# A change to a kernel

A Trainium2 kernel in raw Bass. Each change is traced through the code before it is run; then its result is given, and at the end why.

## The inputs

From the reference program:

~~~python
kernel_name = 'mk_xattn_ffn_d2_seqx_r4_5a370c'
~~~

The reference program's inputs, by name, type and shape:

~~~text
x: float32 [32, 128, 256]
ctx_1024: float32 [32, 128, 256]
mask_BxS_bk1: bool [32, 128]
L0_ffn_w12: float32 [8, 1024, 256]
L0_ffn_w3: float32 [8, 256, 512]
L0_ffn_gate_w: float32 [8, 256]
L1_ffn_w1: float32 [1024, 256]
L1_ffn_b1: float32 [1024]
L1_ffn_w2: float32 [256, 1024]
L1_ffn_b2: float32 [256]
~~~

## The kernel

This version passes the check below. Parts that the changes do not touch are left out, as marked.

~~~python
from contextlib import ExitStack
import concourse.bass as bass
from concourse import mybir
ALU = mybir.AluOpType
ACT = mybir.ActivationFunctionType
DT = mybir.dt
F32, F32R, F16, BF16 = DT.float32, DT.float32r, DT.float16, DT.bfloat16
I32, U32, U8 = DT.int32, DT.uint32, DT.uint8
AX_X = mybir.AxisListType.X
P = 128
T = 32
D = 256
DC = D // P
E = 8
H = 512
HC = H // P
F = 1024
FC = F // P
Q = 4
NQ = T // Q
R = 2 * Q
NR = T // R
NB = 2 * T + E - 1
REGION = T * P + P
SPARE = E * REGION
Z_ROWS = SPARE + (E - 1) * P
ZP = 14
ZW = 2 * D + 8
# ... lines 29 to 35 stand in the diff
LN_EPS = 1e-5
RMS_EPS = 1e-6
QUANT_EPS = 1e-5
NEG_BIG = 1e9
Z_SCALE = 1024.0
ROUND = 1.5 * 2.0 ** 23
LOW_MID = 0x4600
ROUND_LOW = ROUND + LOW_MID
LOW_STEP = 256.0
LOW_OFFSET = 6.0
RSQRT_SEED = 0x5F3759DF
HUGE = 3e38
def after(eng, sem, count):
    if not (isinstance(count, int) and count <= 0):
        eng.wait_ge(sem, count)
def apart(eng, sem, count):
# ... lines 52 to 56 left out
class Chain:
    def __init__(self, eng, sem, start):
        self.eng, self.sem, self.start, self.n = eng, sem, start, 0
    def post(self, ins):
        ins.then_inc(self.sem, 1)
        self.n += 1
    def join(self):
        self.eng.wait_ge(self.sem, self.start + self.n)
    def link(self, ins):
        self.post(ins)
        self.join()
def advance(sequence, n):
    for _ in range(n):
        next(sequence, None)
def rsqrt_steps(dve, chain, y, v, u):
# ... lines 72 to 77 left out
    for _ in range(3):
# ... lines 79 to 82 left out
        chain.post(dve.scalar_tensor_tensor(out=u, in0=u, scalar=-0.5, in1=v, op0=ALU.mult, op1=ALU.mult))
        yield
        chain.join()
        chain.post(dve.scalar_tensor_tensor(out=y, in0=u, scalar=1.5, in1=y, op0=ALU.add, op1=ALU.mult))
        yield
RSQRT_N = 11
def moments(dve, chain, st, mean, var, a):
    chain.post(dve.tensor_tensor(mean, st[:, :, 1], st[:, :, 4], ALU.add))
    chain.post(dve.tensor_tensor(a, st[:, :, 1], st[:, :, 4], ALU.subtract))
# ... lines 92 to 99 left out
    chain.post(dve.scalar_tensor_tensor(out=var, in0=a, scalar=0.25, in1=var, op0=ALU.mult, op1=ALU.add))
# ... lines 101 to 108 left out
def build(nc, x, c_rows, c_turned, mask, w12, w3, gate, w1, b1, w2, b2, out):
# ... lines 110 to 114 left out
    with whole:
# ... lines 116 to 119 left out
        PS = whole.enter_context(nc.psum_tensor("banks", [P, 8, 512], F32))
# ... lines 121 to 141 left out
        with nc.Block() as block:
            @block.sync
            def _(sp):
# ... lines 145 to 147 left out
            def _(pool):
# ... lines 149 to 151 left out
            def _(act):
# ... lines 153 to 155 left out
            def _(pe):
# ... lines 157 to 159 left out
            def _(dve):
# ... lines 161 to 168 left out
def layer0(nc, sem, sbm, PS, X1, ident, ident16, rowmask, W12, W3H, W3L, w12_raw, wsc, blk_exp, blk_row,
# ... lines 170 to 182 left out
    with st:
        def sb(name, shape, dt=F32):
            return st.enter_context(nc.sbuf_tensor(name, shape, dt))
        cT = sb("c_T", [P, Q, DC * P])
        work = sb("work", [P, 7 * D + 2 * E])
        stt = sb("moments_in", [P, 2 * T, 6])
        msum, mdif, var, rst, tmp, nsc, nbi, unit = (sb(n, [P, 2 * T]) for n in (
            "mean_sums", "mean_gaps", "vars", "rstds", "tmps", "norm_scales", "norm_biases", "units"))
        ones = sb("ones", [P, P])
        tri = sb("tri", [P, P])
        a1 = sb("route_work1", [P, 8, E])
        a2 = sb("route_work2", [P, 8, E])
        a3 = sb("route_work3", [P, 8, E])
        a4 = sb("route_work4", [P, 8, E])
        ones16 = sb("ones16", [P, P], F16)
        lower16 = sb("lower16", [P, P], F16)
        gT = sb("gate_T", [P, DC, E])
        mf = sb("mask_in", [P, T], U8)
# ... lines 201 to 206 stand in the diff
        blk_j = sb("block_id", [P, NB])
        y, z, zT = (work[:, 2 * D * n:2 * D * (n + 1)].rearrange("p (u d) -> p u d", u=2) for n in range(3))
        sm = work[:, 6 * D:7 * D].rearrange("p (u s) -> p u s", u=2)
        zp = sb("z_parts", [P, ZP, ZW // 2], I32)
        ss = sb("square_sums", [P, 2 * E])
        tot = sb("total", [P, E])
        ti = sb("exponent", [P, E], I32)
        tj = sb("exponent_inv", [P, E], I32)
        winv = sb("w12_unscale", [P, E])
        LG = sb("logits", [P, 8, E])
        both = sb("both", [P, T, E], F16)
        m1, m2, c2 = (sb(n, [P, T]) for n in ("max1", "max2", "code2"))
        told = sb("told", [P, T, 4])
        c1 = told[:, :, 1]
        sizes = [E * T, NB * (E + 1), NB * (E + 1), NB, NB, E, E, E]
        over, hot, hot2, be, br, n_e, nblk, bend = (
# ... lines 223 to 227 left out
        c_in = [sem("c_in0"), sem("c_in1")]
        w12_in = [sem(f"w12_in{e}") for e in range(E)]
        w3_in0, w3_in = sem("w3_in0"), sem("w3_in")
        g_in, m_in = sem("gate_in"), sem("mask_in")
        ones_made, made, set_up = sem("ones_made"), sem("constants_made"), sem("set_up")
        x_stat, y_made, norms_made = sem("x_stat"), sem("y_made"), sem("norms_made")
        sc_made, sm_made, qp_made, x1_made, x1_stat = (sem(n) for n in (
            "scores_made", "scores_masked", "qproj_made", "x1_made", "x1_stat"))
        z_made, zh_made, zl_made, zt_made, zt_kept, lg_made = (sem(n) for n in (
            "z_made", "z_high_made", "z_low_made", "zt_made", "zt_kept", "logits_made"))
        picked, ranked, put, tables = sem("picked"), sem("ranked"), sem("places_put"), sem("block_tables")
        scattered = [sem(f"z_scattered{k}") for k in range(ZP)]
        zeros_made, tails = sem("zeros_made"), sem("tails_zeroed")
        exped, told_put = sem("gap_exped"), sem("told_put")
        squared, totalled, scaled = sem("w12_squared"), sem("w12_totalled"), sem("w12_scaled")
        w_high, w3_high, w_low = sem("w12_high"), sem("w3_high"), sem("w_low")
# ... lines 244 to 250 stand in the diff
                   (26, 32, 10, 16), (32, 32, 16, 22), (32, 32, 22, 28), (32, 32, 28, 32))
        batch_step = {1: 1, 2: 4, 3: 6, 4: 12, 5: 18, 6: 24, 7: 30, 8: 34}
        spans, col_x, col_z, batch_x, batch_z = [], {}, {}, {}, {}
        n = 0
        for b, (x0, x1, z0, z1) in enumerate(batches):
            lo = n
            for t in range(x0, x1):
                col_x[t], batch_x[t], n = n, b, n + 1
            for t in range(z0 or 0, z1 or 0):
                col_z[t], batch_z[t], n = n, b, n + 1
# ... lines 261 to 269 stand in the diff
            pieces.append(list(zip(cuts[:-1], cuts[1:])))
        pieces_done = [sum(len(p) for p in pieces[:r + 1]) for r in range(len(ROUTES))]
        route_of = {t: r for r, (t0, t1) in enumerate(ROUTES) for t in range(t0, t1)}
# ... lines 273 to 279 stand in the diff
            return raw_w12(W12, w12_raw, e)
        def part12(e, part):
            return part_w12(W12, e, part)
        if True:
            def sync0(sp):
                def load_x(g):
                    sp.dma_start(X1[:, Q * g:Q * g + Q, :], xd[:, Q * g:Q * g + Q, :]).then_inc(rows_in[g], 16)
                def load_c(h):
                    after(sp, sc_made, 2 * h - 2)
                    u = h % 2
                    sp.dma_start(cT[:, 2 * u:2 * u + 2, :], ctd[:, 2 * h:2 * h + 2, :]).then_inc(c_in[u], 16)
                def load_w12(e):
                    sp.dma_start(raw12(e), w12[:, e, :]).then_inc(w12_in[e], 16)
                def load_w3(e):
                    sp.dma_start(W3L[:, e, :, :].bitcast(F32), w3[:, e, :, :]).then_inc(w3_in if e else w3_in0, 16)
                sp.dma_start(gT[:, :, :], gate).then_inc(g_in, 16)
# ... lines 296 to 309 left out
                sp.dma_start(z_rows[SPARE:, :].rearrange("(n p) d -> p n d", p=P),
                             zeros.unsqueeze(1).broadcast_to([P, E - 1, ZW // 2])).then_inc(tails, 16)
                sp.wait_ge(tables, 2)
                _, tail = nc.values_load_multi_w_load_instructions(
                    tail_row[0:1, :], engines=(mybir.EngineType.SP,), min_val=0, max_val=SPARE - P,
# ... lines 315 to 320 left out
            def pool0(pool):
                pool.memset(ones[:, :], 1.0).then_inc(ones_made, 1)
                pool.memset(ident[:, :], 0.0).then_inc(ones_made, 1)
                pool.wait_ge(ones_made, 2)
                pool.affine_select(out=tri[:, :], in_=ones[:, :], compare_op=ALU.is_ge, fill=0.0,
                                   base=0, pattern=[[1, P]], channel_multiplier=-1).then_inc(made, 1)
                pool.affine_select(out=ident[:, :], in_=ident[:, :], compare_op=ALU.not_equal, fill=1.0,
                                   base=0, pattern=[[-1, P]], channel_multiplier=1).then_inc(made, 1)
                pool.wait_ge(made, 2)
                pool.tensor_copy(ident16[:, :], ident[:, :]).then_inc(made, 1)
                pool.tensor_copy(ones16[:, :], ones[:, :]).then_inc(made, 1)
                pool.affine_select(out=lower16[:, :], in_=ones[:, :], compare_op=ALU.is_gt, fill=0.0,
                                   base=0, pattern=[[1, P]], channel_multiplier=-1).then_inc(made, 1)
                def iota(ap, pattern, base):
                    pool.iota(ap, pattern, base=base, channel_multiplier=0,
                              allow_small_or_imprecise_dtypes=True).then_inc(made, 1)
# ... lines 337 to 342 stand in the diff
                pool.iota(told[:, :, 0], [[P, T]], base=PAD + T * P, channel_multiplier=1,
                          allow_small_or_imprecise_dtypes=True).then_inc(made, 1)
                pool.iota(spill[:, :], [[P, NB]], base=0, channel_multiplier=1,
                          allow_small_or_imprecise_dtypes=True).then_inc(made, 1)
                def scatter(t):
                    pool.wait_ge(put, PUT * (route_of[t] + 1))
                    pool.wait_ge(zl_made, t + 1)
                    pool.wait_ge(told_put, pieces_done[route_of[t]])
                    for k in range(2):
                        pool.indirect_dma_start(z_rows[:, :], bass.IndirectOffsetOnAxis(ap=put_at[:, t, k:k + 1], axis=0),
                                                zp[:, t % ZP, :], None).then_inc(scattered[t % ZP], 16)
                for t in range(T):
                    scatter(t)
                pool.wait_ge(w_high, PRE)
                pool.wait_ge(w_low, 3 * PRE)
                pool.sem_inc(w_ready, PRE)
# ... lines 359 to 364 left out
            def act0(act):
# ... lines 366 to 372 left out
                def high_w(e):
                    act.wait_ge(scaled, SCALE)
                    act.wait_ge(squared, 2 * E)
                    after(act, w_low, 3 * (e - 1) + 1 if e else 0)
                    a.activation(part12(e, 0), raw12(e), ACT.Copy, scale=wsc[:, e:e + 1]).then_inc(w_high, 1)
                    act.wait_ge(w3_in0, 16)
                    after(act, w3_in, 16 * (E - 1) if e else 0)
                    a.activation(W3H[:, e, :, :].rearrange("p c d -> p (c d)"),
                                 W3L[:, e, :, :].bitcast(F32).rearrange("p c d -> p (c d)"), ACT.Copy).then_inc(w3_high, 1)
                def make_y(t):
                    after(act, qp_made, t - 1)
                    act.wait_ge(norms_made, NORM * (batch_x[t] + 1))
# ... lines 385 to 387 left out
                def make_z(t):
                    after(act, zl_made, t - 1)
                    after(act, zt_made, t - 1)
                    act.wait_ge(norms_made, NORM * (batch_z[t] + 1))
                    c = col_z[t]
                    a.activation(z[:, t % 2, :], x_row(t), ACT.Identity, scale=nsc[:, c:c + 1],
                                 bias=nbi[:, c:c + 1]).then_inc(z_made, 1)
                def high_z(t):
                    after(act, scattered[t % ZP], 32 * (t // ZP))
                    act.wait_ge(z_made, t + 1)
                    a.activation(zp[:, t % ZP, 0:D // 2].bitcast(F16), z[:, t % 2, :], ACT.Copy).then_inc(zh_made, 1)
                def keep_zt(t):
                    after(act, lg_made, t - 1)
                    act.wait_ge(zt_made, t + 1)
                    a.activation(zT[:, t % 2, :], PS[:, 4 + t % 2, 0:D], ACT.Copy).then_inc(zt_kept, 1)
                def exp_gaps(r):
                    t0, t1 = ROUTES[r]
                    act.wait_ge(picked, PICK * (r + 1))
                    a.activation(told[:, t0:t1, 2], dl[:, t0:t1], ACT.Exp).then_inc(exped, 1)
                for s in range(STEPS):
                    if s - 6 in last_z:
# ... lines 409 to 423 stand in the diff
                    pe.wait_ge(c_in[t // 2 % 2], 16 * (t // 4) + 16)
                    bank = PS[:, t % 2, 0:P]
                    for c in range(DC):
                        chunk = cT[:, t % Q, c * P:(c + 1) * P]
                        pe.matmul(bank, chunk, chunk, start=(c == 0), stop=False)
                    pe.matmul(bank, ident16[:, :], ident16[:, :], start=False, stop=True).then_inc(sc_made, 1)
                def product(t):
                    after(pe, x1_made, t - 1)
                    pe.wait_ge(sm_made, t + 1)
                    pe.wait_ge(y_made, t + 1)
                    pe.matmul(PS[:, 2 + t % 2, 0:D], sm[:, t % 2, :], y[:, t % 2, :], start=True, stop=True)\
                        .then_inc(qp_made, 1)
                def turn_z(t):
                    after(pe, zt_kept, t - 1)
                    pe.wait_ge(z_made, t + 1)
                    for c in range(DC):
                        mm = pe.transpose(PS[:, 4 + t % 2, c * P:(c + 1) * P], z[:, t % 2, c * P:(c + 1) * P], ident[:, :])
                    mm.then_inc(zt_made, 1)
                def logits(t):
                    r = route_of[t]
                    t0 = ROUTES[r][0]
                    if t == t0 and r:
                        pe.wait_ge(picked, PICK * (r - 1) + 1)
                    pe.wait_ge(zt_kept, t + 1)
                    for c in range(DC):
                        mm = pe.matmul(PS[:, 6, (t - t0) * E:(t - t0 + 1) * E], zT[:, t % 2, c * P:(c + 1) * P],
                                       gT[:, c, :], start=(c == 0), stop=(c == DC - 1))
# ... lines 451 to 479 stand in the diff
                        pe.matmul(PS[:, 0, 0:2 * E], ones[:, :], ss[:, :], start=True, stop=True).then_inc(totalled, 1)
                    if s - 5 in last_z:
                        rank(last_z.index(s - 5))
            def dve0(dve):
                v = nc.vector
                def x_moments(t):
                    if t % Q == 0:
                        dve.wait_ge(rows_in[t // Q], 16)
                    v.bn_stats(stt[:, col_x[t], :], x_row(t)).then_inc(x_stat, 1)
                def mask_scores(t):
                    after(dve, qp_made, t - 1)
                    dve.wait_ge(sc_made, t + 1)
                    v.tensor_tensor(sm[:, t % 2, :], PS[:, t % 2, 0:P], tri[:, :], ALU.mult).then_inc(sm_made, 1)
                def add_product(t):
                    dve.wait_ge(qp_made, t + 1)
# ... lines 495 to 498 left out
                def norms(b):
                    lo, hi = spans[b]
# ... lines 501 to 505 left out
                    ch = Chain(dve, norms_made, NORM * b)
                    s_in = stt[:, lo:hi, :]
                    m, g, vr, r, u = (a[:, lo:hi] for a in (msum, mdif, var, rst, tmp))
                    ch.post(v.tensor_tensor(m, s_in[:, :, 1], s_in[:, :, 4], ALU.add))
                    ch.post(v.tensor_tensor(g, s_in[:, :, 1], s_in[:, :, 4], ALU.subtract))
# ... lines 511 to 547 left out
                    ch.post(v.tensor_tensor(nsc[:, lo:hi], r, unit[:, lo:hi], ALU.mult))
                    yield
                    ch.join()
                    ch.post(v.scalar_tensor_tensor(out=nbi[:, lo:hi], in0=m, scalar=-0.5, in1=nsc[:, lo:hi],
                                                   op0=ALU.mult, op1=ALU.mult))
                    assert ch.n == NORM
                def scale():
# ... lines 555 to 557 left out
                    ch.link(v.tensor_reduce(tot[:, :], sums, AX_X, ALU.add))
                    ch.link(v.tensor_scalar(ti[:, :], tot[:, :].bitcast(I32), 23, None, ALU.logical_shift_right))
                    ch.link(v.tensor_scalar(ti[:, :], ti[:, :], 1, None, ALU.add))
                    ch.link(v.tensor_scalar(ti[:, :], ti[:, :], 1, None, ALU.logical_shift_right))
                    ch.post(v.tensor_scalar(tj[:, :], ti[:, :], 39, None, ALU.add))
                    ch.link(v.tensor_scalar(ti[:, :], ti[:, :], -1, 205, ALU.mult, ALU.add))
                    ch.post(v.tensor_scalar(winv[:, :].bitcast(I32), tj[:, :], 23, None, ALU.logical_shift_left))
                    ch.link(v.tensor_scalar(wsc[:, :].bitcast(I32), ti[:, :], 23, None, ALU.logical_shift_left))
                    ch.link(v.tensor_copy(tot[:, :], wsc[:, :]))
                    assert ch.n == SCALE
                def low_z(t):
                    dve.wait_ge(zh_made, t + 1)
                    v.tensor_tensor(zp[:, t % ZP, D // 2:D].bitcast(F16), z[:, t % 2, :], zp[:, t % ZP, 0:D // 2].bitcast(F16), ALU.subtract)\
                        .then_inc(zl_made, 1)
                def low_w(e):
                    dve.wait_ge(w_high, e + 1)
                    after(dve, w_low, 3 * e - 1 if e else 0)
                    for half in range(2):
                        cols = slice(half * 2 * H, (half + 1) * 2 * H)
                        v.scalar_tensor_tensor(out=part12(e, 1)[:, cols], in0=raw12(e)[:, cols], scalar=wsc[:, e:e + 1],
                                               in1=part12(e, 0)[:, cols], op0=ALU.mult, op1=ALU.subtract).then_inc(w_low, 1)
                    dve.wait_ge(w3_high, e + 1)
                    v.tensor_tensor(W3L[:, e, :, :], W3L[:, e, :, :].bitcast(F32), W3H[:, e, :, :].bitcast(F32),
                                    ALU.subtract).then_inc(w_low, 1)
                def choose(r):
                    t0, t1 = ROUTES[r]
                    n = t1 - t0
                    tt = slice(t0, t1)
                    ch = Chain(dve, picked, PICK * r)
                    rev = rev_e[:, :].unsqueeze(1).broadcast_to([P, n, E])
                    def over_e(a):
                        return a[:, tt].unsqueeze(2).broadcast_to([P, n, E])
                    def pick(logits, top, code, one_hot):
                        ch.join()
                        ch.post(v.tensor_reduce(top[:, tt], logits, AX_X, ALU.max))
                        yield
                        ch.join()
                        ch.post(v.tensor_tensor(a1[:, 0:n, :], logits, over_e(top), ALU.is_equal))
# ... lines 596 to 604 left out
                        yield
                    dve.wait_ge(lg_made, t1)
                    ch.post(v.tensor_copy(LG[:, 0:n, :], PS[:, 6, 0:n * E].rearrange("p (t e) -> p t e", e=E)))
                    yield
                    yield from pick(LG[:, 0:n, :], m1, c1, first)
                    ch.join()
                    ch.post(v.scalar_tensor_tensor(out=a2[:, 0:n, :], in0=first[:, tt, :], scalar=-HUGE,
                                                   in1=LG[:, 0:n, :], op0=ALU.mult, op1=ALU.add))
                    yield
                    yield from pick(a2[:, 0:n, :], m2, c2, second)
                    ch.join()
                    ch.post(v.tensor_tensor(both[:, tt, :], first[:, tt, :], second[:, tt, :], ALU.add))
                    ch.post(v.tensor_tensor(dl[:, tt], m2[:, tt], m1[:, tt], ALU.subtract))
                    assert ch.n == PICK
                def put_down(r):
                    t0, t1 = ROUTES[r]
# ... lines 621 to 634 stand in the diff
                        slots = slice(p0 % ZP, p0 % ZP + p1 - p0)
# ... lines 636 to 644 stand in the diff
                    ch.link(v.tensor_tensor_scan(bend, ones[:, 0:E], nblk, 0.0, ALU.mult, ALU.add))
                    ch.post(v.tensor_tensor(shift[:, 0:E], nblk, bend, ALU.subtract))
                    ch.link(v.tensor_scalar(shift[:, E:E + 1], bend[:, E - 1:E], -1.0, None, ALU.mult))
                    ch.post(v.scalar_tensor_tensor(out=shift[:, :], in0=shift[:, :], scalar=float(P), in1=exp_base[:, :],
                                                   op0=ALU.mult, op1=ALU.add))
                    ch.link(v.tensor_tensor(hot[:, :, 0:E], blk_j[:, :].unsqueeze(2).broadcast_to([P, NB, E]),
                                            bend.unsqueeze(1).broadcast_to([P, NB, E]), ALU.is_ge))
                    ch.link(v.tensor_reduce(be, hot[:, :, 0:E], AX_X, ALU.add))
                    ch.post(v.tensor_scalar(blk_exp[:, :], be, float(E - 1), None, ALU.min))
                    ch.post(v.tensor_scalar(blk_code[:, :], be, -1.0, float(E), ALU.mult, ALU.add))
                    ch.link(v.tensor_tensor(hot, exp_e[:, :].unsqueeze(1).broadcast_to([P, NB, E + 1]),
                                            be.unsqueeze(2).broadcast_to([P, NB, E + 1]), ALU.is_equal))
                    ch.link(v.tensor_tensor(hot2, hot, shift[:, :].unsqueeze(1).broadcast_to([P, NB, E + 1]), ALU.mult))
                    ch.link(v.tensor_reduce(br, hot2, AX_X, ALU.add))
                    ch.link(v.scalar_tensor_tensor(out=blk_row[:, :], in0=blk_j[:, :], scalar=float(P), in1=br,
                                                   op0=ALU.mult, op1=ALU.add))
                    ch.link(v.tensor_tensor(hot2[:, :, 0:E], hot[:, :, 0:E],
                                            winv[:, :].unsqueeze(1).broadcast_to([P, NB, E]), ALU.mult))
                    ch.link(v.tensor_reduce(blk_inv[:, :], hot2[:, :, 0:E], AX_X, ALU.add))
                    assert ch.n == TABLES
                v.memset(unit[:, :], 0.375).then_inc(set_up, 1)
                dve.wait_ge(set_up, 1)
                for b, (x0, x1, z0, z1) in enumerate(batches):
                    if z1:
                        v.memset(unit[:, col_z[z0]:col_z[z1 - 1] + 1], 0.375 * Z_SCALE).then_inc(set_up, 1)
                dve.wait_ge(g_in, 16)
                v.tensor_scalar(gT[:, :, :], gT[:, :, :], 1.0 / Z_SCALE, None, ALU.mult).then_inc(set_up, 1)
                dve.wait_ge(m_in, 16)
                v.tensor_scalar(rowmask[:, :], mf[:, :], -NEG_BIG, NEG_BIG, ALU.mult, ALU.add).then_inc(set_up, 1)
                dve.wait_ge(set_up, SET_UP)
# ... lines 675 to 681 stand in the diff
                        norm_links = norms([b for b in batch_step if batch_step[b] == s][0])
                    if s - 6 in last_z:
                        put_down(last_z.index(s - 6))
                    if s - 3 in last_z:
# ... lines 686 to 716 stand in the diff
            return st.enter_context(nc.sbuf_tensor(name, shape, dt))
        win = sb("w12_of_block", [P, 2, 2, DC, 2 * H], F16)
        zturn = sb("z_turned", [P, ZB, 2 * DC, P], F16)
        s = sb("silu_T", [P, H])
        g = sb("hidden_T", [P, H])
        gh = sb("hidden_T_high", [P, 2, H], F32R)
        gl = sb("hidden_T_low", [P, 2, H], F32R)
        ye = sb("expert_out", [P, 2, D])
        z_in = [sem(f"z_turned{n}") for n in range(ZB)]
        ye_out = [sem("ye_out0"), sem("ye_out1")]
        h1_made, h2_made, s_made, g_made = (sem("moe_" + n) for n in ("h1", "h2", "silu", "hidden"))
        win_made = sem("moe_w12_of_block")
        gh_made, gl_made, yo_made, ye_made = (sem("moe_" + n) for n in ("hidden_high", "hidden_low", "y", "ye"))
        told_got, weighed = sem("told_got"), sem("rows_weighed")
        staged, moved_out = rows_in, scattered
        stage = w12_raw[:, :].rearrange("p (n d) -> p n d", d=D)
# ... lines 733 to 735 left out
        def block_values(eng, table, j, most):
            _, found = nc.values_load_multi_w_load_instructions(
# ... lines 738 to 740 left out
        if True:
            def sync1(sp):
# ... lines 743 to 763 left out
                for j in range(NB):
# ... lines 765 to 773 left out
                    if j >= FETCH0:
                        for _ in range(3):
# ... lines 776 to 780 left out
            def pool1(pool):
                def prepare(e):
                    ch = Chain(pool, w_steps, 20 * (e - PRE))
                    raw = raw_w12(W12, w12_raw, e)
                    high, low = (part_w12(W12, e, part) for part in range(2))
                    for n in range(4):
                        cols = slice(n * H, (n + 1) * H)
                        ch.link(pool.tensor_tensor(raw[:, cols], raw[:, cols], wsc[:, e:e + 1].broadcast_to([P, H]), ALU.mult))
                        ch.link(pool.tensor_copy(high[:, cols], raw[:, cols]))
                        ch.link(pool.tensor_tensor(low[:, cols], raw[:, cols], high[:, cols], ALU.subtract))
                    for c in range(HC):
                        ch.link(pool.tensor_copy(W3H[:, e, c, :], W3L[:, e, c, :].bitcast(F32)))
                        ch.link(pool.tensor_tensor(W3L[:, e, c, :], W3L[:, e, c, :].bitcast(F32),
                                                   W3H[:, e, c, :].bitcast(F32), ALU.subtract))
# ... lines 795 to 806 left out
                for e in range(PRE, E):
# ... lines 808 to 813 left out
            def pe1(pe):
# ... lines 815 to 820 left out
                def up(j, u):
                    for half, made in ((0, h1_made), (1, h2_made)):
                        for hc in range(HC):
                            at = half * H + hc * P
                            n = 0
                            for c in range(DC):
                                for zp, wp in ((0, 0), (1, 0), (0, 1)):
                                    k = zp * DC + c
                                    mm = pe.matmul(PS[:, 1 + half + 2 * u, hc * P:(hc + 1) * P],
# ... lines 830 to 832 left out
                        mm.then_inc(made, 1)
                def down(j, u, e):
# ... lines 835 to 837 left out
                    for c in range(HC):
                        for gg, w in ((gh, W3L), (gh, W3H), (gl, W3H)):
                            mm = pe.matmul(PS[:, 6 + u, 0:D], gg[:, u, c * P:(c + 1) * P],
# ... lines 841 to 845 left out
                    mm.then_inc(yo_made, 1)
# ... lines 847 to 850 left out
                pe.wait_ge(picked, PICK * len(ROUTES))
                pe.wait_ge(w3_high, PRE)
                pe.wait_ge(w_low, 3 * PRE)
# ... lines 854 to 893 left out
            def dve1(dve):
# ... lines 895 to 908 left out
                def rest_g(j, u):
                    after(dve, yo_made, j - 1)
                    dve.wait_ge(gh_made, j + 1)
                    v.tensor_tensor(gl[:, u, :], g[:, :], gh[:, u, :].bitcast(F32), ALU.subtract).then_inc(gl_made, 1)
                def weigh(b):
# ... lines 914 to 918 left out
                    ch.link(v.tensor_scalar(share[:, 0:n], told_in[:, cols, 2], 1.0, None, ALU.add))
# ... lines 920 to 922 left out
                    ch.link(v.tensor_tensor(hit[:, 0:n], hit[:, 0:n], told_in[:, cols, 2], ALU.max))
                    ch.post(v.tensor_tensor(dest[:, cols], aim[:, 0:n], spill[:, cols], ALU.max))
                    ch.link(v.tensor_tensor(weight[:, cols], hit[:, 0:n], share[:, 0:n], ALU.mult))
# ... lines 926 to 929 left out
                dve.wait_ge(w_low, 3 * PRE)
# ... lines 931 to 962 left out
def layer1(nc, sem, PS, X1, ident, ident16, rowmask, token_rows, cd, ctd, b1, b1_rows, b2, w1, w2, od, steps_done):
    st = ExitStack()
    with st:
        def sb(name, shape, dt=F32):
            return st.enter_context(nc.sbuf_tensor(name, shape, dt))
# ... lines 968 to 1011 left out
        NORMS = ((0, Q), (Q, R)) + tuple((t, t + R) for t in range(R, T, R))
        norm_of = [[t0 <= t < t1 for t0, t1 in NORMS].index(True) for t in range(T)]
        taken_at = {s: [t for t in ((R + s, R + Q + s) if s < Q else (R + Q + s,)) if t < T] for s in range(T)}
        summed = [(t, n) for t0 in (0, Q) for n in range(2) for t in range(t0, t0 + Q)]
        summed += [(t, n) for s in range(T) for n in range(2) for t in taken_at[s]]
        sums_done = {tn: i + 1 for i, tn in enumerate(summed)}
        d = sb("x_centred", [P, R, D])
        xb = sb("x_plus_b2", [P, R, D])
        t1 = sb("x_rounded", [P, Q, D])
# ... lines 1021 to 1042 left out
        NORMED = tuple((t, t + R) for t in range(0, T, R))
        L1, L2 = 7, 5 + RSQRT_N
        LATE = 9
        XT, BT, YS = 7, 6, (5, 0)
# ... lines 1047 to 1052 left out
        if True:
# ... lines 1054 to 1097 left out
            def gpsimd(pool):
# ... lines 1099 to 1108 left out
                def centre(t):
                    after(pool, t1_made, t - (R - 1))
                    pool.wait_ge(fnorms, 2 + NORM_N * [t0 <= t < t1 for t0, t1 in NORMED].index(True))
                    pool.tensor_tensor(d[:, t % R, :], X1[:, t, :], fmean[:, t:t + 1].broadcast_to([P, D]), ALU.subtract)\
                        .then_inc(d_made, 1)
                def round_x(t):
# ... lines 1115 to 1117 left out
                    pool.tensor_scalar(t1[:, t % Q, :], d[:, t % R, :], k1[:, t % R:t % R + 1], ROUND_LOW, ALU.mult, ALU.add)\
# ... lines 1119 to 1222 left out
            def tensor(pe):
                pe.wait_ge(steps_done, E + 1)
                def turn(i, k):
                    after(pe, qt_kept, R * i + (k - 1))
                    pe.wait_ge(q_made, R * i + (k + 1))
                    for c in range(DC):
                        mm = pe.transpose(PS[:, k % 2, c * P:(c + 1) * P], qs[:, k, c * P:(c + 1) * P], ident[:, :])
                    mm.then_inc(qt_made, 1)
                def scores(i, k):
# ... lines 1232 to 1234 left out
                    for c in range(DC):
                        mm = pe.matmul(PS[:, 2, 0:P], qT[:, k % 2, c * P:(c + 1) * P],
                                       cTs[:, k, c * P:(c + 1) * P], start=(c == 0), stop=(c == DC - 1))
                    mm.then_inc(sc_made, 1)
# ... lines 1239 to 1260 left out
                def mid_sums():
                    pe.wait_ge(w_sign, 2)
                    pe.wait_ge(scales_made, 4)
                    for c in range(FC):
                        mm = pe.matmul(PS[0:2, 6, 0:D], low_sel[:, :], w2q[:, c, :], start=(c == 0), stop=(c == FC - 1))
                    mm.then_inc(w_mid, 1)
# ... lines 1267 to 1270 left out
                def turn_x(t):
                    after(pe, xt_kept, t)
                    pe.wait_ge(t1_made, t + 1)
                    for c in range(DC):
                        mm = pe.transpose(PS[:, XT, 0:P].bitcast(F16)[:, c * P:(c + 1) * P],
                                          low_half(t1[:, t % Q, c * P:(c + 1) * P]), ident16[:, :])
                    mm.then_inc(xt_made, 1)
                def turn_b(b):
                    pe.wait_ge(links1, L1 * (b + 1))
                    after(pe, bt_kept, b)
                    for n in range(Q):
                        mm = pe.transpose(PS[0:3, BT, n * P:(n + 1) * P], ial3[:, n, :].bitcast(F32), ident[:, :])
                    mm.then_inc(bt_made, 1)
                def up(t):
# ... lines 1285 to 1292 left out
                    for half in range(2):
                        mm = pe.matmul(PS[:, 1 + half, :], ialT[:, t // Q % 2, (t % Q) * P:(t % Q + 1) * P],
                                       b3[:, half * 512:(half + 1) * 512], start=False, stop=True)
                    mm.then_inc(h_made, 1)
                def turn_h(t):
# ... lines 1298 to 1302 left out
                    for c in range(FC):
                        mm = pe.transpose(PS[:, 3 + t % 2, :].bitcast(F16)[:, c * P:(c + 1) * P],
                                          low_half(t2[:, t % Q, c * P:(c + 1) * P]), ident16[:, :])
                    mm.then_inc(ht_made, 1)
                def down(t):
                    after(pe, fin_made, t - 1)
                    pe.wait_ge(ht_kept, t + 1)
                    bank = PS[:, YS[t % 2], 0:D]
                    pe.matmul(bank, one16[0:2, :], w2mid[0:2, :], start=True, stop=False)
                    for c in range(FC):
                        mm = pe.matmul(bank, hT[:, t % 2, c * P:(c + 1) * P], w2q[:, c, :], start=False, stop=(c == FC - 1))
                    mm.then_inc(y_made, 1)
# ... lines 1315 to 1331 left out
            def vector(dve):
# ... lines 1333 to 1341 left out
                def norms(b):
# ... lines 1343 to 1350 left out
                    ch.post(v.tensor_tensor(g, s_in[:, :, 1], s_in[:, :, 4], ALU.subtract))
# ... lines 1352 to 1408 left out
                def group(i):
                    for k in range(R):
# ... lines 1411 to 1414 left out
                        for t in taken_at.get(s, ()):
                            sum_own(t, 0)
                        advance(chain, 2)
                        advance(f, 1)
                        at_tile(add_out, i, k, 4)
                        advance(chain, 2)
                        advance(f, 1)
                        for t in taken_at.get(s, ()):
                            sum_own(t, 1)
                        at_tile(invert, i, k, 3)
                        advance(chain, 1)
                        advance(f, 1)
                        at_tile(moments_x3, i, k, 5)
                        for t in taken_at.get(s, ()):
                            moments_x(t)
                        advance(chain, 1 if CHAIN_AT.get(s + 1) == CHAIN_AT.get(s) else LINKS)
                        advance(f, 1 if FFN_AT.get(s + 1) == FFN_AT.get(s) else NORM_N)
# ... lines 1432 to 1439 left out
                        if T <= s < T + Q:
                            advance(first_x, 2)
                def b1_parts():
# ... lines 1443 to 1445 left out
                    v.tensor_tensor(bhl[:, 1, :], b1c[:, :], bhl[:, 0, :].bitcast(F32), ALU.subtract).then_inc(b3_made, 1)
# ... lines 1447 to 1453 left out
                CHAIN_AT = {s: b + 1 for s, b in CHAIN_AT.items()}
                FFN_AT = {s: n for n, s0 in enumerate((15, 23, 31)) for s in range(s0, s0 + 5)}
                coming = [norms(b) for b in range(len(NORMS))]
                for t0 in (0, Q):
                    for n in range(2):
                        for t in range(t0, t0 + Q):
                            sum_own(t, n)
                    for t in range(t0, t0 + Q):
                        moments_x(t)
                    if t0 == 0:
                        advance(coming[0], LINKS)
                        b1_parts()
                def ffn_norms(t0, t1, before):
                    cols = slice(t0, t1)
                    ch = Chain(dve, fnorms, before)
                    m, vr, y, u = (a[:, cols] for a in (fmean, fvar, frst, ftmp))
                    dve.wait_ge(x3_stat, t1)
# ... lines 1471 to 1473 left out
                    ch.post(v.tensor_tensor(u, st3[:, cols, 1], st3[:, cols, 4], ALU.subtract))
# ... lines 1475 to 1493 left out
                def scale_x(b):
# ... lines 1495 to 1515 left out
                    ch.post(v.tensor_copy(ial3[:, :, 0:2], ial[:, :].unsqueeze(2).broadcast_to([P, Q, 2])))
                    yield
                    ch.join()
                    ch.post(v.tensor_tensor(ial3[:, :, 2], ial[:, :], ial3[:, :, 0].bitcast(F32), ALU.subtract))
# ... lines 1520 to 1559 left out
                normed = [ffn_norms(t0, t1, NORM_N * n) for n, (t0, t1) in enumerate(NORMED)]
# ... lines 1561 to 1566 left out
                for s in range(T + LATE):
                    if s % Q == 0 and s + Q < T:
                        advance(chain_x, L1)
# ... lines 1570 to 1572 left out
                    advance(chain_x, 1)
                    for t in ([s - 5] if 0 <= s - 5 < T - Q else range(T - Q, T) if s == T + 1 else ()):
                        round_h(t)
                    advance(normed[3], 2 if s < 12 else NORM_N)
                    advance(chain_x, 1)
                    advance(chain_h, 1)
                    if 0 <= s - 1 < T:
                        largest_h(s - 1)
                    advance(chain_x, 1)
                    advance(chain_h, 1)
                    if s % Q == 0 and 0 < s <= T:
                        advance(chain_h, L2)
                        chain_h = scale_h(s // Q - 1)
                        advance(chain_h, 1)
                    advance(chain_x, 1)
                    advance(chain_h, 1)
                    if 0 <= s - 8 < T:
                        finish(s - 8)
                    advance(chain_x, 1)
                    advance(chain_h, 1)
# ... lines 1593 to 1598 left out
def kernel(x, ctx_1024, mask_BxS_bk1, L0_ffn_w12, L0_ffn_w3, L0_ffn_gate_w, L1_ffn_w1, L1_ffn_b1, L1_ffn_w2, L1_ffn_b2):
# ... lines 1600 to 1619 left out
    for name, a in laid.items():
# ... lines 1621 to 1627 left out
~~~

## The check

Each version is built for the chip and then run in the instruction-level simulator with its race detector on. The run must end, and the outputs must be finite and agree with the reference within bounds. A version can fail by a data race, a semaphore race, a deadlock, NaN or inf, wrong values, a read of memory that it has not written, or a refusal by the build. The simulator fills memory that was never written with NaN and refuses most reads of bytes that still belong to an earlier tile. The race detector takes semaphore waits and drains, with what follows from them, as order. Queue order serves between TensorE's matmuls and transposes, except in the row-tile case below; on another engine it does not order a compute instruction's write after an earlier compute instruction's read, whatever the distance. It also counts as data races, when nothing orders them, two engines on one PSUM bank and 32-partition quadrant, reads included; two matmuls from different row tiles of one tiling mode into one bank and quadrant; and two Pool instructions in which different Q7 cores both read or both write the same 16 partitions, the cores being counted from each operand's start partition. A wait on an engine's compute instruction covers its earlier compute instructions. Most reads of SBUF or PSUM bytes last written under another tensor's name are refused, padding included.

## Change 1, to the kernel above

~~~diff
--- before.py
+++ after.py
@@ -29,7 +29,7 @@
 PAD = NB * P
 TOKENS = PAD + 2 * T * P
 DIRECT = 22
-PRE = 5
+PRE = 2
 WEIGH = 7
 ZB = 4
 READ = 8
@@ -201,6 +201,7 @@
         rev_e = sb("rev_expert", [P, E])
         exp_e = sb("expert_id", [P, E + 1])
         exp_base = sb("region_row", [P, E + 1])
+        next_row = sb("next_rows", [P, 2, E])
         put_at = sb("places_in_regions", [P, T, 2], U32)
         tail_row = sb("tail_row", [P, E], I32)
         edge_t = sb("edges", [P, T])
@@ -244,7 +245,7 @@
         SCALE = 9
         SET_UP = 9
         NORM = 17
-        PICK, PUT = 14, 6
+        PICK, PUT = 14, 7
         TABLES = 18
         TAILS = 16 * (E + 1)
         batches = ((0, 4, None, None), (4, 8, None, None), (8, 16, None, None), (16, 20, 0, 4), (20, 26, 4, 10),
@@ -261,9 +262,11 @@
             spans.append((lo, n))
         x_stat_step = {0: (4, 8), 1: (8, 10), 2: (10, 13), 3: (13, 16), 4: (16, 18), 5: (18, 20)}
         x_stat_step.update({t - 14: (t, t + 1) for t in range(20, T)})
-        z_step = {t: t + 7 if t < 4 else t + 9 for t in range(T)}
-        z_tile = {s: t for t, s in z_step.items()}
-        ROUTES = tuple((t, t + Q) for t in range(0, T, Q))
+        z_step = {t: t + 7 if t < 4 else t + 9 for t in range(T - 9)}
+        z_step.update({T - 9 + n: T + n // 2 for n in range(4)})
+        z_step.update({T - 5 + n: T + 2 + (n + 1) // 2 for n in range(5)})
+        z_tiles = {s: [t for t in z_step if z_step[t] == s] for s in range(T + 12)}
+        ROUTES = ((0, 4), (4, 8), (8, 13), (13, 18), (18, 23), (23, 28), (28, 32))
         pieces = []
         for t0, t1 in ROUTES:
             cuts = [t0] + [t for t in range(t0 + 1, t1) if t % ZP == 0] + [t1]
@@ -273,7 +276,6 @@
         last_z = [z_step[t1 - 1] for t0, t1 in ROUTES]
         STEPS = last_z[-1] + 8
         SQUARE0 = 9
-        prepared = tuple(range(last_z[-1], last_z[-1] + PRE))
         def x_row(t):
             return X1[:, t, :]
         def raw12(e):
@@ -337,6 +339,7 @@
                 iota(rev_e[:, :], [[-1, E]], E)
                 iota(exp_e[:, :], [[1, E + 1]], 0)
                 iota(exp_base[:, :], [[REGION, E + 1]], 0)
+                iota(next_row[:, 0, :], [[REGION, E]], 0)
                 iota(edge_t[:, :], [[P, T]], 0)
                 iota(blk_j[:, :], [[1, NB]], 0)
                 pool.memset(told[:, :, 3], 0.0).then_inc(made, 1)
@@ -409,15 +412,15 @@
                         exp_gaps(last_z.index(s - 6))
                     if s < T:
                         make_y(s)
-                    if s in z_tile:
-                        make_z(z_tile[s])
-                        high_z(z_tile[s])
-                    if s - 1 in z_tile:
-                        keep_zt(z_tile[s - 1])
+                    for t in z_tiles[s]:
+                        make_z(t)
+                        high_z(t)
+                    for t in z_tiles.get(s - 1, ()):
+                        keep_zt(t)
                     if SQUARE0 <= s < SQUARE0 + 2 * E:
                         square(s - SQUARE0)
-                    if s in prepared:
-                        high_w(prepared.index(s))
+                for e in range(PRE):
+                    high_w(e)
             def pe0(pe):
                 def scores(t):
                     after(pe, sm_made, t - 1)
@@ -451,29 +454,28 @@
                     mm.then_inc(lg_made, 1)
                 def rank(r):
                     t0, t1 = ROUTES[r]
-                    tn = t1 + (t1 == T)
+                    tn = t1 + 1
                     pe.wait_ge(picked, PICK * (r + 1))
-                    after(pe, put, PUT * (r - 1) + 1 if r else 0)
+                    after(pe, put, PUT * r)
                     bank = PS[:, 7, 0:(tn - t0) * E]
                     pe.matmul(bank[:, 0:(t1 - t0) * E], lower16[:, :], both[:, t0:t1, :].rearrange("p t e -> p (t e)"),
                               start=True, stop=False, skip_group_check=True)
-                    for t in range(tn - 1):
-                        lo = max(t + 1, t0)
-                        mm = pe.matmul(bank[:, (lo - t0) * E:], ones16[:, :],
-                                       both[:, t:t + 1, :].broadcast_to([P, tn - lo, E]),
-                                       start=False, stop=(t == tn - 2), skip_group_check=True)
+                    for t in range(t0, t1):
+                        mm = pe.matmul(bank[:, (t + 1 - t0) * E:], ones16[:, :],
+                                       both[:, t:t + 1, :].broadcast_to([P, t1 - t, E]),
+                                       start=False, stop=(t == t1 - 1), skip_group_check=True)
                     mm.then_inc(ranked, 1)
-                pe.wait_ge(made, 13)
+                pe.wait_ge(made, 14)
                 pe.wait_ge(set_up, SET_UP)
                 for s in range(STEPS):
                     if s < T:
                         scores(s)
                     if 1 <= s <= T:
                         product(s - 1)
-                    if s - 2 in z_tile:
-                        logits(z_tile[s - 2])
-                    if s - 1 in z_tile:
-                        turn_z(z_tile[s - 1])
+                    for t in z_tiles.get(s - 2, ()):
+                        logits(t)
+                    for t in z_tiles.get(s - 1, ()):
+                        turn_z(t)
                     if s == T + 2:
                         pe.wait_ge(sm_made, T)
                         pe.wait_ge(squared, 2 * E)
@@ -621,14 +623,16 @@
                     n = t1 - t0
                     tt = slice(t0, t1)
                     ch = Chain(dve, put, PUT * r)
-                    base_e = exp_base[:, 0:E].unsqueeze(1).broadcast_to([P, n, E])
+                    base_e = next_row[:, r % 2, :].unsqueeze(1).broadcast_to([P, n, E])
                     dve.wait_ge(ranked, r + 1)
+                    ch.join()
                     ch.link(v.tensor_tensor(a3[:, 0:n, :], PS[:, 7, 0:n * E].rearrange("p (t e) -> p t e", e=E), base_e,
                                             ALU.add))
                     for k, hot_k in enumerate((first, second)):
                         ch.link(v.tensor_tensor(a4[:, 0:n, :], hot_k[:, tt, :], a3[:, 0:n, :], ALU.mult))
                         ch.link(v.tensor_reduce(pos[:, tt, k], a4[:, 0:n, :], AX_X, ALU.add))
                     ch.post(v.tensor_copy(put_at[:, tt, :], pos[:, tt, :]))
+                    ch.post(v.tensor_tensor(next_row[:, (r + 1) % 2, :], PS[:, 7, n * E:(n + 1) * E], next_row[:, r % 2, :], ALU.add))
                     assert ch.n == PUT
                     dve.wait_ge(exped, r + 1)
                     for p0, p1 in pieces[r]:
@@ -636,9 +640,10 @@
                         v.tensor_copy(zp[:, slots, D:ZW // 2].bitcast(F32), told[:, p0:p1, :]).then_inc(told_put, 1)
                 def block_tables():
                     ch = Chain(dve, tables, 0)
-                    last = T - ROUTES[-1][0]
-                    ch.link(v.tensor_copy(n_e, PS[:, 7, last * E:(last + 1) * E]))
-                    ch.post(v.tensor_tensor(tail_row[:, :], n_e, exp_base[:, 0:E], ALU.add))
+                    ends = next_row[:, len(ROUTES) % 2, :]
+                    dve.wait_ge(put, PUT * len(ROUTES))
+                    ch.post(v.tensor_copy(tail_row[:, :], ends))
+                    ch.link(v.tensor_tensor(n_e, ends, exp_base[:, 0:E], ALU.subtract))
                     ch.link(v.tensor_tensor(over, n_e.unsqueeze(2).broadcast_to([P, E, T]),
                                             edge_t[:, :].unsqueeze(1).broadcast_to([P, E, T]), ALU.is_gt))
                     ch.link(v.tensor_reduce(nblk, over, AX_X, ALU.add))
@@ -675,7 +680,7 @@
                 for t in range(Q):
                     x_moments(t)
                 advance(norms(0), NORM)
-                dve.wait_ge(made, 13)
+                dve.wait_ge(made, 14)
                 norm_links = choice_links = iter(())
                 for s in range(STEPS):
                     if s in batch_step.values():
@@ -686,31 +691,33 @@
                         choice_links = choose(last_z.index(s - 3))
                     if s < T:
                         mask_scores(s)
-                    advance(norm_links, 3)
-                    advance(choice_links, 3)
+                    advance(norm_links, 1)
+                    advance(choice_links, 1)
                     for t in range(*x_stat_step.get(s, (0, 0))):
                         x_moments(t)
-                    advance(norm_links, 2)
+                        advance(norm_links, 1)
+                        advance(choice_links, 1)
                     if 1 <= s <= T:
                         add_product(s - 1)
-                    advance(norm_links, 2)
-                    advance(choice_links, 3)
-                    if s - 1 in z_tile:
-                        low_z(z_tile[s - 1])
-                    advance(norm_links, 2)
-                    advance(choice_links, 2)
+                    advance(norm_links, 1)
+                    advance(choice_links, 1)
+                    for t in z_tiles.get(s - 1, ()):
+                        low_z(t)
+                        advance(norm_links, 1)
+                        advance(choice_links, 1)
                     if 2 <= s <= T + 1:
                         x1_moments(s - 2)
-                    advance(norm_links, NORM)
-                    if s - 4 in last_z:
-                        advance(choice_links, PICK)
+                    for _ in range(NORM):
+                        advance(norm_links, 1)
+                        if s - 4 in last_z or s > T:
+                            advance(choice_links, 1)
                     if s == T:
                         v.memset(cT[:, 0:2, :], 0.0).then_inc(zeros_made, 1)
                     if s == T + 3:
                         scale()
-                    if s in prepared:
-                        low_w(prepared.index(s))
                 block_tables()
+                for e in range(PRE):
+                    low_w(e)
     st = ExitStack()
     with st:
         def sb(name, shape, dt=F32):
~~~

### Trace

1. Hunks in order.
- `PRE` 5→2: split of weight preparation between ACT/DVE and Pool.
- New `next_row` [P,2,E] F32, 64 bytes per partition.
- `PUT` 6→7.
- New `z_step`, `z_tiles` lists, uneven `ROUTES`; `prepared` removed.
- New iota on `made`.
- ACT loop: tile lists; `high_w` after the loop.
- `rank`: bank 7, within-route sums, wait `PUT * r`; PE waits `made` 14.
- PE loop uses lists.
- `put_down`: base from `next_row`, a join, a seventh op.
- `block_tables`: reads `next_row` instead of PSUM.
- DVE loop: finer interleaving; `low_w` after `block_tables`.

2. Schedule values. `z_step`: tiles 0-3 at 7-10, tiles 4-22 at 13-31, 23,24 at 32, 25,26 at 33, 27 at 34, 28,29 at 35, 30,31 at 36. `last_z` = 10,16,21,26,31,34,36; `STEPS` = 44. `z_tiles` has keys 0..43, so ACT's `z_tiles[s]` always exists. Each step's `choose` starts at 13,19,24,29,34,37,39 and ends at the following step (14,20,25,30,35,38,40), where 17 advances run. No generator is replaced while unfinished. `norms` gets 17 advances within its own step, as before.

3. Does each z tile have its norm and moments? Batch 7 (22-27) starts at DVE step 30, after `x1_moments(27)` at step 29; tile 22 is made at ACT step 31. Batch 8 (28-31) starts at 34, after `x1_moments(31)` at 33; tile 28 is made at 35. Batch 5 starts at 18 and tile 10 comes at 19. No wait runs backwards.

4. Can two tiles per step deadlock two-deep `z` and banks 4/5? ACT step 33: `make_z(25)` wants `zl_made` 24 and `zt_made` 24, from DVE and PE step 33. `make_z(26)` wants 25 of each. PE step 33 issues `logits(22)`, then `turn_z(23)`, needing `zt_kept` 22, and `turn_z(24)`, needing 23; `keep_zt(22)` was ACT step 32. Then `keep_zt(24)` needs `lg_made` 23, given by `logits(22)`. ACT step 36: `make_z(31)` needs `turn_z(29)`, which needs `zt_kept` 28 from ACT step 35; that keep needed `lg_made` 26, from `logits(25)` in PE step 35. The ring always advances.

5. Bank 6 reuse. `logits(23)` at PE step 34 waits `picked` 57; `choose(4)` posts it in DVE step 34 after `lg_made` 23, from PE step 33. `logits(28)` at PE 37 waits 71, posted in DVE 37 after `put_down(4)`. That needs `ranked` 5 (PE 36) and `exped` 5 (top of ACT 37). ACT 36 does not need DVE 37. `logits(8)` at PE 19 waits 15, posted in DVE 19 after `mask_scores(19)`, whose scores PE issued first. Closed.

6. `zp` ring of 14. `high_z(27)` at ACT 34 needs tile 13 scattered, route 3, `put_down(3)` at DVE 32. `high_z(31)` needs tile 17, same route. `high_z(22)` to `high_z(26)` need tiles 8-12, route 2, put down at 27. `high_z(18)` at 27 needs route 1, put down at 22. Pieces: (13,18) is cut at 14 into slots 13 and 0-3; (8,13), (18,23) and (23,28) fit slots 8-12, 4-8 and 9-13; 28-31 go to 0-3. No slice crosses the end.

7. `rank`, middle trip r=3 (13,18): 6 column groups, 48 columns. The start matmul writes 40 columns and clears the bank's bits. For t=13 the slice is groups 1-5 with a broadcast of 5; for t=17, group 5 with a broadcast of 1. Shapes agree. Group 5 is first touched without start: its bits are clear, so it overwrites and then accumulates, by the Trainium skill's PSUM page on has_written bits. All writes are from one array tile in queue order. Group 5 ends as the route's count per expert on every partition.

8. Is bank 7 overwritten under a reader? `after(pe, put, PUT * r)` waits for all seven posts of `put_down(r-1)`, including the new PSUM read. r=6: PE step 41 needs DVE step 40. r=5: PE 39 needs DVE 37. Ordered and reachable.

9. `put_down`: one link, four links, two posts, total 7, matching the assert. `next_row[:, 0]` comes from the iota. The join at the start of trip r waits `put` 7r, so the previous write of `next_row[:, r % 2]` and the previous read of the other slot are complete. At r=0 it is a wait for 0, met at once. The new op has one PSUM input, an SBUF input and an SBUF F32 output: legal for VectorE. `put_at` is post 6 and `scatter` waits for 7 per route, so it is covered.

10. Are positions unchanged? Base `REGION*e` plus earlier route counts plus the within-route prefix equals the former global prefix plus `exp_base`. Values stay below 33792, exact in fp32.

11. `made`: two selects, ident16, ones16, lower16, then rev_e, exp_e, exp_base, next_row, edge_t, blk_j, memset, told, spill = 14. PE and DVE wait 14. Other waiters on `made` besides Pool's own wait for 2, if any, stand in omitted lines.

12. `block_tables`: seven routes end in slot 1, and `len(ROUTES) % 2` is 1. `wait_ge(put, 49)` orders the read. The post of `tail_row` and link of `n_e` keep the count at 18; SP's `tables` wait of 2 covers `tail_row`. Later PE writes to bank 7 follow `down` for u=1, behind DVE's hidden-state increments, which come after the put wait.

13. Weights. `high_w(1)` waits `w_low` 1, given by `low_w(0)` after `block_tables`, which needs nothing from ACT's tail. `low_w(0)` waits `w_high` 1 and `w3_high` 1; ACT's need `scaled` from DVE step 35. No cycle. Pool waits `w_high` 2 and `w_low` 6 before handing out `w_ready`. Through `high_w(1)`, that includes `w3_in` for all experts and `squared` for every raw block. `prepare(2)` overwrites what `raw12(1)` may occupy only after `low_w(1)`. `Chain` starts at 20*(e-PRE): 4*3+4*2=20 links, consistent for six experts. Consumers of `w_ready` and parts of Pool's phase 1 are omitted.

14. Removed waits: the bank 7 read in `block_tables` is gone together with its need. The finer DVE interleave leaves each chain's own joins in place, and norm and choice scratch are distinct.

15. Weighing: no fault appears. The riskiest new access is the ping-pong `next_row` with bank 7, closed by the opening `ch.join()` and `after(pe, put, PUT * r)`. Residual risk lies in unseen uses of `PRE` and `w_ready`. The forecast is a pass.

Verdict before the run: it passes the check (chance of passing: 84 in 100).

### Result

The version passed the check.

## Why change 1 passed

A near version deadlocked:

~~~text
DeadlockException: Deadlock detected!
simulate(): machine quiescent with 25 timeline(s) still parked — deadlock:
  core 0 I-119: parked on SemWait { wait: SyncWait { sync_type: semaphore, id: 142, ant_name: Some("block_tables"), wait_mode: sem_ge_imm, wait_value: Some(2), wait_reg: None }, receive_overhead_ns: 0 }
  core 0 I-14796: parked on SemWait { wait: SyncWait { sync_type: semaphore, id: 134, ant_name: Some("z_high_made"), wait_mode: sem_ge_imm, wait_value: Some(26), wait_reg: None }, receive_overhead_ns: 7 }
[cut]
~~~

From that version to this one:

~~~diff
--- before.py
+++ after.py
@@ -30,5 +30,5 @@
 TOKENS = PAD + 2 * T * P
 DIRECT = 22
-PRE = 5
+PRE = 2
 WEIGH = 7
 ZB = 4
@@ -263,8 +263,9 @@
         x_stat_step = {0: (4, 8), 1: (8, 10), 2: (10, 13), 3: (13, 16), 4: (16, 18), 5: (18, 20)}
         x_stat_step.update({t - 14: (t, t + 1) for t in range(20, T)})
-        z_step = {t: t + 7 if t < 4 else t + 9 for t in range(T - 8)}
-        z_step.update({T - 8 + n: T + n // 2 + (n > 3) for n in range(8)})
+        z_step = {t: t + 7 if t < 4 else t + 9 for t in range(T - 9)}
+        z_step.update({T - 9 + n: T + n // 2 for n in range(4)})
+        z_step.update({T - 5 + n: T + 2 + (n + 1) // 2 for n in range(5)})
         z_tiles = {s: [t for t in z_step if z_step[t] == s] for s in range(T + 12)}
-        ROUTES = ((0, 4), (4, 8), (8, 12), (12, 16), (16, 24), (24, 28), (28, 32))
+        ROUTES = ((0, 4), (4, 8), (8, 13), (13, 18), (18, 23), (23, 28), (28, 32))
         pieces = []
         for t0, t1 in ROUTES:
@@ -276,5 +277,4 @@
         STEPS = last_z[-1] + 8
         SQUARE0 = 9
-        prepared = tuple(range(last_z[-1], last_z[-1] + PRE))
         def x_row(t):
             return X1[:, t, :]
@@ -420,6 +420,6 @@
                     if SQUARE0 <= s < SQUARE0 + 2 * E:
                         square(s - SQUARE0)
-                    if s in prepared:
-                        high_w(prepared.index(s))
+                for e in range(PRE):
+                    high_w(e)
             def pe0(pe):
                 def scores(t):
@@ -716,7 +716,7 @@
                     if s == T + 3:
                         scale()
-                    if s in prepared:
-                        low_w(prepared.index(s))
                 block_tables()
+                for e in range(PRE):
+                    low_w(e)
     st = ExitStack()
     with st:
~~~

The tightest place is the two-deep ring of `z` and banks 4/5. Each ACT step runs every `make_z` before `keep_zt` of the previous step's tiles. Each PE step runs `logits` before `turn_z`.

The near version's `z_step` gave tile 23 step 32 by `t + 9`, and tiles 24 and 25 step 32 by `T - 8 + n`: three tiles. `make_z(25)` waits for `zt_made` 24, which `turn_z(23)` gives in PE step 33. PE first runs `logits(22)`, which waits for `zt_kept` 23. `keep_zt(22)` gives that, but ACT issues it after `make_z(25)`. So `high_z(25)` never runs, and `low_z(25)` parks on `z_high_made` 26, as the message shows. The `block_tables` wait for 2 follows from DVE being stuck. The message prints neither the ACT nor the PE wait; the cycle comes from the code.

Here 23 and 24 share step 32, 25 and 26 step 33, and 27 stands alone at 34. With at most two, the second needs only the turn of the previous step's last tile, and the first that of the tile before it.

A second cycle seems to wait in the near version (not run that far): `high_z(30)` at step 36 needs tile 16 scattered, but route (16,24) is put down at DVE step 38, after `low_z(30)` in step 37. Route (13,18) is put down at 32.

On a chip. No chip run of this version is shown, and a pass in the simulator leaves that open.

The trace in hindsight. The forecast was right. Step 4 decided it, with step 6 for the `zp` ring: together they run the waits for two tiles a step and place `put_down(3)` at DVE step 32 before `high_z(27)` at ACT 34. Step 4 does not say that three tiles would close a cycle, but its counts are correct. Step 2 is false in one point: it has every `choose` end in the step after its start, but `s > T` runs the 17 advances in steps 34, 37 and 39 too, so the last three end in the step where they start. This is earlier than the trace says and does no harm. The end of step 12 on later bank 7 writes, step 13 on what `raw12(1)` shares and on `w_ready`, and step 14's "norm and choice scratch are distinct" rest partly on left-out lines. The pass settles for the simulator the doubts over `PRE`, `w_ready` and other waiters on `made`.

To carry over. When a software pipeline is changed to take several tiles in one step, count the tiles per step where two formulas for the step meet, and run the ring waits in each engine's issue order. Check too that each ring slot's release step comes before its reuse.
